# A change to a kernel

A Trainium2 kernel in raw Bass. Each change is traced through the code before it is run; then its result is given, and at the end why.

## The inputs

From the reference program:

~~~python
kernel_name = 'mk_sandwich_d2_jaxref_r4_2e6fb7'
~~~

The reference program's inputs, by name, type and shape:

~~~text
L0_attn_x: float32 [8, 1024, 256]
L0_attn_W_attn: float32 [256, 768]
L0_attn_b_attn: float32 [768]
L0_attn_W_proj: float32 [256, 256]
L0_attn_b_proj: float32 [256]
L0_ffn_w_router: float32 [256]
L0_ffn_W_qkv: float32 [768, 256]
L0_ffn_W_out: float32 [256, 256]
L0_ffn_g1: float32 [256]
L0_ffn_g2: float32 [256]
L0_ffn_W1: float32 [682, 256]
L0_ffn_W2: float32 [682, 256]
L0_ffn_W3: float32 [256, 682]
L1_attn_Wq: float32 [256, 256]
L1_attn_bq: float32 [256]
L1_attn_Wk: float32 [256, 256]
L1_attn_bk: float32 [256]
L1_attn_Wv: float32 [256, 256]
L1_attn_bv: float32 [256]
L1_attn_Wo: float32 [256, 256]
L1_attn_bo: float32 [256]
L1_attn_sample_idx: int32 [35]
L1_ffn_ln_gamma: float32 [256]
L1_ffn_ln_beta: float32 [256]
L1_ffn_fc1_q: int32 [256, 1024]
L1_ffn_fc1_scales: float32 [2, 1024]
L1_ffn_fc1_bias: float32 [1024]
L1_ffn_fc2_q: int32 [1024, 256]
L1_ffn_fc2_scales: float32 [8, 256]
L1_ffn_fc2_bias: float32 [256]
~~~

## The kernel

This version passes the check below. Parts that the changes do not touch are left out, as marked.

~~~python
import itertools
import math
from contextlib import ExitStack
import numpy as np
import concourse.bass as bass
from concourse import mybir
F32 = mybir.dt.float32
BF16 = mybir.dt.bfloat16
I32 = mybir.dt.int32
U32 = mybir.dt.uint32
ALU = mybir.AluOpType
ACT = mybir.ActivationFunctionType
AX = mybir.AxisListType
P = 128
B, T, C = 8, 1024, 256
NT = T // P
KC = C // P
H = 16
D = C // H
HC = H // KC
BANK = 512
NHALF = T // BANK
SCALE = 1.0 / math.sqrt(D)
CAP = 128
DFF = 682
FT = -(-DFF // P)
S = 35
S1 = S + 1
HU = H * S
MT = 5
MR = HU // MT
F2 = 1024
F2T = F2 // P
XS = 3
PARTS_ALL = 3
EPS_LN = 1e-5
EPS_RMS = 1e-6
NEG = -1e30
ROUNDS_C = CAP // 8
ROUNDS_E = -(-S // 8)
EARLY_B = 5
TOP_LIGHT = 8
LATE_B = B - EARLY_B
GROUPS = 2
GB = B // GROUPS
GH = GB * H
class Memory:
    def __init__(self, nc):
        self.nc = nc
        self.stack = ExitStack()
        self.sems = []
    def __enter__(self):
        self.stack.__enter__()
        return self
    def __exit__(self, *e):
        return self.stack.__exit__(*e)
    def sb(self, name, shape, dt=F32):
        return self.stack.enter_context(self.nc.sbuf_tensor(name, shape, dt))
    def sem(self, name):
        s = self.stack.enter_context(self.nc.semaphore(name))
        self.sems.append(s)
        return s
    def clear(self):
        numbers = sorted(s.num for s in self.sems)
        first = numbers[0]
        for n, number in enumerate(numbers):
            if n + 1 == len(numbers) or numbers[n + 1] != number + 1:
                self.nc.sync.sem_clear(range(first, number + 1))
                first = numbers[n + 1] if n + 1 < len(numbers) else None
        self.nc.all_engine_barrier()
def placed_in(space, table):
    out = {}
    for name, (at, shape) in table.items():
        flat = space[:, at:at + math.prod(shape)]
        letters = "abc"[:len(shape)]
        split = f"p ({' '.join(letters)}) -> p {' '.join(letters)}"
        out[name] = flat.rearrange(split, **dict(zip(letters, shape))) if len(shape) > 1 else flat
    return out
def spread(ap, axis, n):
    ap = ap.unsqueeze(axis)
    shape = list(ap.shape)
    shape[axis] = n
    return ap.to_broadcast(shape)
def over_partitions(row, n=P):
    return row.partition_broadcast(n)
BIASES = {
# ... lines 87 to 91 left out
def attention_setup(nc, io, w, ps, mem, e):
# ... lines 93 to 111 left out
    def begin_sync(sp):
        sp.dma_start(mem["x"][:, :, :], io["x"][0].rearrange("(j p) c -> p j c", p=P)).then_inc(e["x_in"], 16)
        with nc.allow_non_contiguous_dma(reason="a few columns of a bias"):
            for dst, src in loads:
                sp.dma_start(dst, src).then_inc(loaded, 16)
    def begin_gpsimd(g):
        nc.gpsimd.memset(ones[:, :], 1.0).then_inc(made, 1)
        nc.gpsimd.memset(w["ident"][:, :], 0.0).then_inc(made, 1)
        nc.gpsimd.memset(w["bdmask"][:, :, :], 1.0).then_inc(made, 1)
        nc.gpsimd.memset(w["mhalf"][:, :], -0.5)
# ... lines 122 to 143 left out
    def begin_vector(v):
        nc.vector.memset(w["zeros32"][:, :], 0.0)
        nc.vector.memset(mem["mask_q"][:, 0:BANK - P], 0.0)
        nc.vector.memset(w["zeros16"][:, :], 0.0).then_inc(zeroed, 1)
        nc.vector.memset(mem["val"][:, :, :, D:32], 0.0)
        nc.vector.memset(mem["mx"][:, :, :, :], -3e38)
        nc.vector.drain()
        nc.vector.memset(mem["val"][:, :, :, D:D + 1], 1.0)
    def setup_vector(v):
        v.wait_ge(loaded, 16 * len(loads))
        for src, dst, n in [(wqkv_raw[:, k, :], w["wqkv"][:, k, :], P) for k in range(KC)] \
# ... lines 155 to 197 left out
    def setup_tensor(pe):
        pe.wait_ge(turned, 1)
        for n in range(2 * KC):
            last = nc.tensor.matmul(ps[:, 6, n:n + 1], brot[0:1, n * P:(n + 1) * P], one[:, :],
                                    start=True, stop=True)
        last.then_inc(cols, 1)
        for k in range(KC):
            last = nc.tensor.matmul(ps[:, 5, 0:C], bvrep[:, k, :], w["wproj"][:, k, :],
                                    start=(k == 0), stop=(k == KC - 1))
        last.then_inc(rows, 1)
    return begin_sync, begin_gpsimd, begin_vector, setup_vector, setup_tensor
TABLES = {
# ... lines 210 to 214 left out
ATTENTION_WEIGHTS = {
# ... lines 216 to 218 left out
MOD_WEIGHTS = {
# ... lines 220 to 223 left out
OTHER_WEIGHTS = {
# ... lines 225 to 229 left out
LAST_WEIGHTS = {"fc1": ([P, KC, F2], F32), "fc2": ([P, F2T, C], F32)}
SPACE = 9216
IN_ATTENTION = {"x": (0, (NT, C)), "xnt": (2048, (KC, T)), "qk": (4096, (2, T)), "part": (6144, (2, PARTS_ALL * T // 2))}
IN_LATER = {
# ... lines 234 to 237 left out
IN_SPARSE = {"x": (2048, (XS * NT, C)), "xmr": (8192, (KC, P)), "vmb": (8448, (C,))}
SETS = 4
HS = H // SETS
PARTS = PARTS_ALL
Q_PARTS = (0, 0, 0, 1, 1, 2)
K_PARTS = (0, 1, 2, 0, 1, 0)
ROWS = len(Q_PARTS) * D
ROWS_M = ROWS + PARTS
SET_CHUNK = SETS // KC
PRODUCTS = len(Q_PARTS)
RUNS = (((0, 3, 0, True), (3, 2, 1, True), (5, 1, 2, True)), ((0, 3, 0, False), (3, 2, 0, False), (5, 1, 0, True)))
MU = [(hh, i, n, min(BANK, (i + 1) * P - n * BANK))
      for hh in range(HS) for i in range(NT) for n in range(NHALF) if (i + 1) * P > n * BANK]
EU = [(n, j, max(n * BANK, j * P), (n + 1) * BANK - max(n * BANK, j * P))
      for n in range(NHALF) for j in range((n + 1) * BANK // P)]
EARLY = 12
RING = (0, 1, 7)
RING_STEPS = ("max", "rows", "t1", "t2", "proj", "xt", "qk", "v", "weights", "scores", "tok")
STAGED = (
# ... lines 257 to 260 left out
TURNED = {
# ... lines 262 to 302 left out
WEIGHT_GROUPS = 20
def parts_on_vector(step):
    _, b, r, chunk, n = step
    return b == 0 and (r, n) != (1, 0)
def attention_steps():
# ... lines 308 to 311 left out
    def put(at, *steps):
        beside[at].extend(steps)
    for b in range(B):
        now, before, behind = turn * b, turn * (b - 1), turn * (b + 1)
# ... lines 316 to 398 left out
        cut = [rest[len(rest) * n // 3:len(rest) * (n + 1) // 3] for n in range(3)]
# ... lines 400 to 410 left out
    return order
def layer_stats(nc, stats, mv, tile, j):
    nc.vector.bn_stats(stats[:, j, :], tile)
    nc.vector.drain()
    return nc.vector.bn_aggr(mv[:, j, :], stats[:, j, :])
def rstd_of(nc, var, out, w, n, eps, ready, tmp, count):
    nc.gpsimd.tensor_scalar(tmp, var, eps, None, ALU.add).then_inc(ready, 1)
    nc.gpsimd.wait_ge(ready, count)
    return nc.gpsimd.tensor_tensor(out, tmp, w["mhalf"][:, 0:n], ALU.pow)
MOMENT_STEPS = 9
def rstd_and_shift(nc, stats, rstd, shift, w, mom, ready, count):
    diff, sums, spread_, square = (mom[:, n, :] for n in range(4))
    g = nc.gpsimd
    g.tensor_tensor(diff, stats[:, :, 1], stats[:, :, 4], ALU.subtract).then_inc(ready, 1)
    g.tensor_tensor(sums, stats[:, :, 1], stats[:, :, 4], ALU.add).then_inc(ready, 1)
    g.tensor_tensor(spread_, stats[:, :, 2], stats[:, :, 5], ALU.add).then_inc(ready, 1)
    g.wait_ge(ready, count + 1)
    g.tensor_tensor(square, diff, diff, ALU.mult).then_inc(ready, 1)
# ... lines 429 to 439 left out
KEEP_STEPS = 11
def kept_rows(nc, rstd, shift, w, mom, keep, ready, count):
    grow, away, scale, offset = (keep[:, n, :] for n in range(4))
    sums, var = mom[:, 1, :], mom[:, 3, :]
    g = nc.gpsimd
    g.tensor_tensor(offset, rstd, rstd, ALU.mult).then_inc(ready, 1)
    g.tensor_scalar(var, var, -EPS_LN, None, ALU.add).then_inc(ready, 1)
    g.wait_ge(ready, count + 2)
    g.tensor_scalar(offset, offset, -EPS_LN, 1.0 + EPS_LN, ALU.mult, ALU.add).then_inc(ready, 1)
    g.wait_ge(ready, count + 3)
    g.tensor_tensor(scale, offset, w["mhalf"][:, 0:NT], ALU.pow).then_inc(ready, 1)
    g.wait_ge(ready, count + 4)
    g.tensor_tensor(grow, rstd, scale, ALU.mult).then_inc(ready, 1)
    g.tensor_tensor(away, shift, scale, ALU.mult)
    g.wait_ge(ready, count + 5)
    g.tensor_scalar(grow, grow, 1.0, None, ALU.add).then_inc(ready, 1)
    g.wait_ge(ready, count + 6)
    g.tensor_tensor(var, var, grow, ALU.mult).then_inc(ready, 1)
    g.wait_ge(ready, count + 7)
    g.tensor_tensor(var, var, grow, ALU.mult).then_inc(ready, 1)
    g.wait_ge(ready, count + 8)
    g.tensor_scalar(var, var, EPS_LN, None, ALU.add).then_inc(ready, 1)
    g.wait_ge(ready, count + 9)
    g.tensor_tensor(scale, var, w["mhalf"][:, 0:NT], ALU.pow).then_inc(ready, 1)
    g.tensor_scalar(offset, sums, -0.5, None, ALU.mult)
    g.wait_ge(ready, count + 10)
    g.tensor_tensor(scale, scale, grow, ALU.mult).then_inc(ready, 1)
    g.wait_ge(ready, count + 11)
    return g.tensor_tensor(offset, offset, scale, ALU.mult)
def attention_loop(nc, io, w, ps):
    with Memory(nc) as m:
        mem = {
            "hstats": m.sb("hstats", [P, NT, 6]), "hmom": m.sb("hmom", [P, 4, NT]),
            "hrstd": m.sb("hrstd", [P, NT]), "hshift": m.sb("hshift", [P, NT]),
            "sq": m.sb("sq", [P, H, T], BF16),
            "sk": m.sb("sk", [P, H, T], BF16),
            "val": m.sb("val", [P, NT, H, 32]),
# ... lines 477 to 480 left out
            "pt": m.sb("pt", [P, 3, HS, BANK]),
            "yt": m.sb("yt", [P, SETS, T]),
            "rs": m.sb("rs", [P, 2, H]),
# ... lines 484 to 489 left out
            "junk": m.sb("junk", [P, NT, C], BF16),
# ... lines 491 to 513 left out
def attention_all(nc, io, w, ps, mem, e):
    order = attention_steps()
    numbers = {step: k for k, step in enumerate(s for s in order if s[0] in RING_STEPS)}
    filled, taken = e["bank_filled"], e["bank_taken"]
    n_eu = len(EU)
    turn = SETS * n_eu
    x, xnt, qk, part, sq, sk, val = (mem[n] for n in ("x", "xnt", "qk", "part", "sq", "sk", "val"))
    mx, nm, nmr, nmp, pt, yt = (mem[n] for n in ("mx", "nm", "nmr", "nmp", "pt", "yt"))
    att, ynt, xr = (mem[n] for n in ("att", "ynt", "xr"))
    sct, s8, top, idx, idxf = (mem[n] for n in ("sct", "s8", "top", "idx", "idxf"))
    R = HS * NT
# ... lines 525 to 533 left out
    def bank_use(step):
        return numbers[step] % len(RING), numbers[step] // len(RING)
    def halves_before(b, r, chunk, n):
        return NHALF * (KC * b + chunk) + n
    def until_taken(engine, step):
        slot, uses = bank_use(step)
        engine.wait_ge(taken[slot], uses + 1)
    def until_filled(engine, step):
        slot, uses = bank_use(step)
        engine.wait_ge(filled[slot], uses + 1)
    def until_split(engine):
        for r in range(2):
            engine.wait_ge(e["parts_ready"][r], halves_before(B - 1, r, KC - 1, NHALF - 1) + 1)
            for chunk in range(KC):
                engine.wait_ge(e["parts_out"][2 * chunk + r], 16 * len(RUNS[r]) * B)
# ... lines 549 to 554 left out
    with nc.Block() as block:
# ... lines 556 to 752 left out
                    nc.vector.tensor_copy(w["tok"][:, 0:EARLY_B], mem["tokf"][:, :])
# ... lines 754 to 805 left out
                    nc.vector.scalar_tensor_tensor(mem["junk"][:, j, :], att[:, j, :], 1.0, w["router"][:, :],
                                                   ALU.mult, ALU.mult, accum_out=w["scores"][:, b, j:j + 1])\
                        .then_inc(e["scored"], 1)
        @block.tensor
        def _(pe):
            for step in order:
# ... lines 812 to 826 left out
                elif kind == "scores":
                    mine = of_group[a[0]]
                    pe.wait_ge(e["scored"], NT * mine.stop)
                    nc.tensor.transpose(ps[0:NT * (mine.stop - mine.start), bank, 0:P],
                                        w["scores"][:, mine, :].rearrange("p b j -> p (b j)"),
                                        w["ident"][:, :]).then_inc(filled[slot], 1)
                elif kind == "tok":
                    pe.wait_ge(e["idx_ready"], 1)
                    nc.tensor.transpose(ps[:, bank, 0:EARLY_B], idxf[:, :], w["ident"][0:EARLY_B, 0:EARLY_B])\
# ... lines 836 to 848 left out
                elif kind == "rows":
                    pe.wait_ge(e["nm_ready"], nth[step] + 1)
                    nc.tensor.transpose(ps[0:R, bank, 0:P], nm[:, :, :].rearrange("p h i -> p (h i)"),
                                        w["ident"][:, :]).then_inc(filled[slot], 1)
                elif kind == "exp":
                    s, g, pair = a
# ... lines 855 to 941 left out
        def _(act):
            for step in order:
# ... lines 944 to 956 left out
                elif kind == "scores":
# ... lines 958 to 961 left out
                    rows = NT * (mine.stop - mine.start)
                    nc.scalar.copy(sct[0:rows, :], ps[0:rows, RING[slot], 0:P]).then_inc(taken[slot], 1)
                elif kind == "exp":
                    s, g, pair = a
# ... lines 966 to 972 left out
                    nc.scalar.activation(pt[:, u % 3, 2 * pair:2 * pair + 2, 0:n], ps[:, bank:bank + 2, 0:n],
                                         ACT.Exp, scale=SCALE).then_inc(e["exp_done"], 1)
                elif kind == "y_out":
                    s, half = a
                    act.wait_ge(e["av_done"], turn * b + s * n_eu + sum(1 for u in EU if u[0] <= half))
                    if b and s == 0:
                        for i in range(NT):
                            until_taken(act, ("t1", b - 1, i))
                    nc.scalar.copy(yt[:, s, half * BANK:(half + 1) * BANK], ps[:, 6, :]).then_inc(e["yt_ready"], 1)
                elif kind == "x_norm":
                    j, = a
# ... lines 984 to 1001 left out
                elif kind == "rows":
                    act.wait_ge(filled[slot], uses + 1)
                    if nth[step]:
                        act.wait_ge(e["nmp_ready"], nth[step])
                    nc.scalar.copy(nmr[:, :], ps[0:R, RING[slot], 0:P]).then_inc(taken[slot], 1)
                elif kind == "qk":
                    r, chunk, n = a
# ... lines 1009 to 1018 left out
                elif kind == "v":
                    chunk, n = a
                    act.wait_ge(filled[slot], uses + 1)
                    if b:
                        act.wait_ge(e["av_done"], turn * (b - 1) + (chunk + 1) * SET_CHUNK * n_eu)
                    nc.scalar.copy(val[:, 4 * n:4 * n + 4, chunk * HC:(chunk + 1) * HC, 0:D],
                                   ps[:, RING[slot], :].rearrange("p (j h d) -> p j h d", j=4, d=D))\
                        .then_inc(taken[slot], 1)
                elif kind == "t2":
                    i, = a
                    act.wait_ge(filled[slot], uses + 1)
                    if i >= 2:
                        until_filled(act, ("proj", b, i - 2))
                    elif b:
                        until_filled(act, ("proj", b - 1, NT - 2 + i))
                    nc.scalar.copy(ynt[:, i % 2, :, :],
                                   ps[:, RING[slot], 0:C].rearrange("p (k t) -> p k t", k=KC))\
                        .then_inc(taken[slot], 1)
PAIRS = 3
SINGLES = 2
PAIR_STEPS = ("s", "pt", "gate", "up", "xt", "q", "qt", "ms", "flip")
SINGLE_STEPS = ("hnt", "k_t", "q_t", "val", "o", "ot", "xa", "hnt2", "ff", "xst", "ks", "tok")
ROUND_BEHIND = ("ks", "q")
PERIOD = 20
PRODUCTS_AT = {
    ("hnt",): (105.5, 103.5), ("q_t",): (110, 111), ("k_t",): (112, 113), ("s", 0): (114.5, 115),
    ("s", 1): (116, 117), ("val",): (116, 115), ("pt", 0): (125, 127.5), ("pt", 1): (125.5, 126.5),
    ("o",): (133, 134.5), ("ot",): (136, 134.5), ("xa",): (138.5, 138.5), ("hnt2",): (148, 147.5),
    ("gate",): (151, 152), ("up",): (153.5, 154.5), ("ff",): (158, 158.5), ("xst",): (180.5, 177),
    ("xt", 0): (184.5, 179.5), ("xt", 1): (184.5, 181.5), ("ks",): (185.5, 185.5), ("q", 0): (188, 189),
    ("q", 1): (194.5, 195), ("qt", 0): (195.5, 192), ("qt", 1): (199, 195.5), ("ms", 0): (200, 200),
    ("ms", 1): (200.5, 200), ("ms", 2): (200.5, 200), ("ms", 3): (201, 200), ("ms", 4): (204.5, 201.5),
    ("ms", 5): (204.5, 203.5), ("ms", 7): (209.5, 211), ("ms", 6): (216.5, 217.5),
}
OTHERS_AT = {
    ("l1",): 93, ("xs",): 96, ("hn",): 98, ("pick",): 107.5, ("r1",): 111, ("exp", 0): 115.5, ("exp", 1): 117,
    ("less", 0): 117, ("less", 1): 118, ("hn2",): 144.5, ("r2",): 155, ("x2",): 165, ("xn2",): 168.5, ("r3",): 177,
    ("r4",): 181.5, ("put",): 189, ("samp",): 191.5, ("load",): 207.5, ("store_q",): 210.5,
}
RANKS_AT = (
    0, 96, 96.5, 105, 108, 114, 119.5, 124.5, 133.5, 139, 150.5, 151, 165, 167, 179.5, 188.5,
)
TOK_AT = (191, 188.5)
def integer_weights(io, w):
    quant = [(io["L1_ffn_fc1_q"][k * P:(k + 1) * P, :], io["L1_ffn_fc1_scales"][k, :], w["fc1"][:, k, :], 1)
             for k in range(KC)]
    return quant + [(io["L1_ffn_fc2_q"][n * 4 * P:(n + 1) * 4 * P, :],
                     io["L1_ffn_fc2_scales"][n * 4:(n + 1) * 4, :].rearrange("k n -> (k n)"),
                     w["fc2"][:, n * 4:(n + 1) * 4, :].rearrange("p k n -> p (k n)"), 4) for n in range(2)]
def mod_order():
    def placed(places, once):
        steps = [(PERIOD * b + at, (kind[0], b, *kind[1:])) for b in range(B) for kind, at in places.items()]
        return [step for _, step in sorted(steps + once)]
    def with_top(steps, rounds):
        out, since = [], None
        for n, step in enumerate(steps):
            out.append(step)
            measured = sum(s[0] == "ms" and s[1] < GB for s in steps[:n + 1])
            if measured == GB * NT and since is None:
                out.append(("flip", 0))
                since = 0
            elif since is not None and rounds and step[0] in ROUND_BEHIND and since < ROUNDS_E:
                out.append(("round", 0, since))
                since += 1
        return out + [("flip", 1)]
    ranks = [(at, ("rank", 0, n)) for n, at in enumerate(RANKS_AT)]
    products = placed({kind: at for kind, (at, _) in PRODUCTS_AT.items()}, [(TOK_AT[0], ("tok", 0))])
    others = placed(OTHERS_AT | {kind: at for kind, (_, at) in PRODUCTS_AT.items()}, ranks + [(TOK_AT[1], ("tok", 0))])
    others.insert(others.index(("k_t", 0)) + 1, ("prepare", 0))
    for n in range(4):
        others.insert(others.index(("r4", n + 2)) + 1, ("unpack", n))
    return with_top(products, False), with_top(others, True)
def top_round(nc, w, group, n, numbered):
    ms, top, idx, num = (w[f"{name}{group}"] for name in ("ms", "top", "idx", "num"))
# ... lines 1093 to 1095 left out
    nc.vector.drain()
    nc.vector.max_index(idx[:, t8], top[:, t8], ms[:, :])
    nc.vector.drain()
    if n < ROUNDS_E - 1:
        nc.vector.match_replace(ms[:, :], top[:, t8], ms[:, :], -3e38)
        return
    nc.vector.tensor_copy(num[:, :], idx[:, :])
    nc.vector.drain()
    nc.vector.tensor_scalar(num[:, :], num[:, :], float(H), w["first"][0:GH, group:group + 1], ALU.mult, ALU.add)
    nc.vector.drain()
    nc.vector.tensor_copy(idx[:, :], num[:, :]).then_inc(numbered, 1)
def top_rows_of(io, group):
    return io["top_rows"][group * GB:(group + 1) * GB].rearrange("b (h u) -> (b h) u", u=S)
def mod_loop(nc, io, w, ps):
    with Memory(nc) as m:
        mem = {
            "xg": m.sb("xg", [P, 4, C]), "xs": m.sb("xs", [P, 3, C]), "hn": m.sb("hn", [P, 2, C]),
            "hnt": m.sb("hnt", [P, 2, KC, P]), "qt": m.sb("cqt", [P, 2, KC, P]), "kbd": m.sb("kbd", [P, KC, HC, P]),
            "val": m.sb("cval", [P, 2, H, D + 1]), "sm": m.sb("sm", [P, H, P]), "smx": m.sb("smx", [P, 2, H]),
            "pt": m.sb("cpt", [P, H, P]), "rs": m.sb("crs", [P, 2, H]), "o": m.sb("co", [P, 2, C]),
            "ot": m.sb("cot", [P, 2, KC, P]), "xa": m.sb("xa", [P, 3, C]), "junk": m.sb("cjunk", [P, 2, C]),
            "ss": m.sb("ss", [P, 2]), "hn2": m.sb("hn2", [P, 2, C]), "hnt2": m.sb("hnt2", [P, 2, KC, P]),
            "gate": m.sb("gate", [P, 2, FT, P]), "xp": m.sb("xp", [P, 2, C]), "x2s": m.sb("x2s", [P, 2, C]),
            "xn2s": m.sb("xn2s", [P, 2, C]),
            "stats": m.sb("cstats", [P, 3, 2, 6]), "mv": m.sb("cmv", [P, 3, 2, 2]), "var": m.sb("cvar", [P, 5, 2]),
            "scale": m.sb("cscale", [P, 5, 2]),
            "xn": m.sb("cxn", [P, 2, NT, C]), "sx": m.sb("sx", [S, 2, C]), "xst": m.sb("xst", [P, 2, KC, S]),
            "ksbd": m.sb("ksbd", [P, 2, KC, HC, S]), "xnt": m.sb("cxnt", [P, KC, T]), "q": m.sb("cq", [P, NT, C]),
            "qtt": m.sb("qtt", [P, KC, T]),
            "s8": m.sb("cs8", [LATE_B, T]), "top": m.sb("ctop", [LATE_B, CAP]), "idx": m.sb("cidx", [LATE_B, CAP], U32),
            "idxf": m.sb("cidxf", [LATE_B, CAP]), "tokf": m.sb("ctokf", [P, LATE_B]),
            "sidx": m.sb("sidx", [S, 1], I32), "sidxf": m.sb("sidxf", [S, 1]), "sampf": m.sb("sampf", [S, B]),
        }
        names = """l1_stat l1_step l1_rstd l1_rms hn_ready xa_ss rms_step rms_ready hn2_ready
            l2_stat l2_step l2_rstd l3_stat l3_step l3_rstd chosen ksbd_ready q_stored xnt_stored top_ready top_stored
            codes_in unpacked biases_in sample_in scores_in prepared idx_ready tok_ready""".split()
        e = {n: m.sem("c_" + n) for n in names}
        for name in ("picked", "x2_put", "xn2_put", "loaded", "sampled", "less_ready", "exp_done"):
            e[name] = [m.sem(f"c_{name}{n}") for n in range(2)]
        e["pair_filled"] = [m.sem(f"c_pair_filled{n}") for n in range(PAIRS)]
        e["pair_taken"] = [m.sem(f"c_pair_taken{n}") for n in range(PAIRS)]
        e["single_filled"] = [m.sem(f"c_single_filled{n}") for n in range(SINGLES)]
        e["single_taken"] = [m.sem(f"c_single_taken{n}") for n in range(SINGLES)]
        mod_all(nc, io, w, ps, mem, e)
        m.clear()
def mod_all(nc, io, w, ps, mem, e):
    products, others = mod_order()
    pair_number = {step: k for k, step in enumerate(s for s in products if s[0] in PAIR_STEPS)}
    single_number = {step: k for k, step in enumerate(s for s in products if s[0] in SINGLE_STEPS)}
    (xg, xs, hn, hnt, qt, kbd, val, sm, smx, pt, rs, o, ot, xa, junk, ss, hn2, hnt2, gate, xp, x2s, xn2s, stats, mv, var,
     scale, xn, sx, xst, ksbd, xnt, q, qtt) = (mem[n] for n in """xg xs hn hnt qt kbd val sm smx pt rs o ot xa junk ss
        hn2 hnt2 gate xp x2s xn2s stats mv var scale xn sx xst ksbd xnt q qtt""".split())
    s8, top, idx, idxf, tokf, sidx, sidxf, sampf = (mem[n] for n in "s8 top idx idxf tokf sidx sidxf sampf".split())
    x1_rows, x2_rows, xn2_rows = (io[n].rearrange("b t c -> (b t) c") for n in ("x1", "x2", "xn2"))
    def use(step):
        if step[0] in PAIR_STEPS:
            slot, uses = pair_number[step] % PAIRS, pair_number[step] // PAIRS
            return e["pair_filled"][slot], e["pair_taken"][slot], uses
        slot, uses = single_number[step] % SINGLES, single_number[step] // SINGLES
        return e["single_filled"][slot], e["single_taken"][slot], uses
    def bank(step):
        if step[0] in PAIR_STEPS:
            slot = pair_number[step] % PAIRS
            return ps[:, 2 * slot:2 * slot + 2, :]
        return ps[:, 2 * PAIRS + single_number[step] % SINGLES, :]
    def until_filled(engine, *step):
        filled, _, uses = use(step)
        engine.wait_ge(filled, uses + 1)
    def until_taken(engine, *step):
        _, taken, uses = use(step)
        engine.wait_ge(taken, uses + 1)
    def until_measured(engine, group):
        numbers = [pair_number["ms", b, j] for b in range(group * GB, (group + 1) * GB) for j in range(NT)]
        for slot in range(PAIRS):
            engine.wait_ge(e["pair_taken"][slot], max(n for n in numbers if n % PAIRS == slot) // PAIRS + 1)
    def rows_of(tok, b):
        return bass.IndirectOffsetOnAxis(ap=tok[:, b:b + 1], axis=0)
    quant = integer_weights(io, w)
    with nc.Block() as block:
        @block.sync
        def _(sp):
# ... lines 1177 to 1192 left out
            for step in others:
# ... lines 1194 to 1201 left out
                elif kind == "store_q":
                    until_taken(sp, "xt", b, 0)
                    until_taken(sp, "xt", b, 1)
                    sp.dma_start(io["xnt"][b].rearrange("p (k t) -> p k t", k=KC), xnt[:, :, :]).then_inc(e["xnt_stored"], 16)
                    until_taken(sp, "q", b, 0)
                    until_taken(sp, "q", b, 1)
# ... lines 1208 to 1217 left out
        def _(g):
            for step in others:
# ... lines 1220 to 1257 left out
                elif kind == "r3":
# ... lines 1259 to 1261 left out
                    g.wait_ge(e["l2_step"], b + 1)
                    nc.gpsimd.tensor_tensor(scale[:, 3, two], var[:, 3, two], w["mhalf"][:, 0:1], ALU.pow)\
                        .then_inc(e["l2_rstd"], 1)
                elif kind == "r4":
                    g.wait_ge(e["l3_stat"], b + 1)
                    nc.gpsimd.tensor_scalar(var[:, 4, two], mv[:, 2, b % 2, 1:2], EPS_LN, None, ALU.add)\
                        .then_inc(e["l3_step"], 1)
                    g.wait_ge(e["l3_step"], b + 1)
                    nc.gpsimd.tensor_tensor(scale[:, 4, two], var[:, 4, two], w["mhalf"][:, 0:1], ALU.pow)\
                        .then_inc(e["l3_rstd"], 1)
                elif kind == "put":
                    g.wait_ge(e["chosen"], b + 1)
                    nc.gpsimd.indirect_dma_start(xn2_rows, rows_of(w["tok"], b), xn2s[:, b % 2, :], None)\
                        .then_inc(e["xn2_put"][b % 2], 16)
                    nc.gpsimd.indirect_dma_start(x2_rows, rows_of(w["tok"], b), x2s[:, b % 2, :], None)\
                        .then_inc(e["x2_put"][b % 2], 16)
                elif kind == "samp":
                    g.wait_ge(e["prepared"], 1)
                    g.wait_ge(e["xn2_put"][b % 2], 16 * (b // 2 + 1))
                    if b >= 2:
                        until_filled(g, "xst", b - 2)
                    nc.gpsimd.indirect_dma_start(sx[:, b % 2, :], None, xn2_rows, rows_of(w["samp"], b))\
                        .then_inc(e["sampled"][b % 2], 16)
        @block.vector
        def _(v):
            def moments(row, src, which):
                nc.vector.bn_stats(stats[:, which, row, :], src)
                nc.vector.drain()
                return nc.vector.bn_aggr(mv[:, which, row, :], stats[:, which, row, :])
            nc.vector.memset(val[:, :, :, D:D + 1], 1.0)
            for step in others:
                kind, b, a = step[0], step[1], step[2:]
                r = b % 2
                if kind in PAIR_STEPS or kind in SINGLE_STEPS:
                    filled, taken, uses = use(step)
                    src = bank(step)
                if kind == "flip":
                    v.wait_ge(filled, uses + 1)
                    nc.vector.tensor_copy(w[f"ms{b}"][:, :].rearrange("g (n t) -> g n t", n=NHALF), src[0:GH, :, :])\
                        .then_inc(taken, 1)
                elif kind == "round":
                    top_round(nc, w, b, a[0], e["top_ready"])
                elif kind == "prepare":
                    v.wait_ge(e["sample_in"], 16)
                    nc.vector.tensor_copy(sidxf[:, :], sidx[:, :])
                    nc.vector.tensor_scalar(w["centre"][:, :], w["ident"][0:S, 0:S], -1.0 / S, None, ALU.add)
                    nc.vector.drain()
                    nc.vector.tensor_scalar(sampf[:, :], w["base"][0:S, :], sidxf[:, 0:1], None, ALU.add)
# ... lines 1310 to 1327 left out
                elif kind == "tok":
# ... lines 1329 to 1331 left out
                    nc.vector.drain()
                    nc.vector.tensor_copy(w["tok"][:, EARLY_B:B], tokf[:, :]).then_inc(e["tok_ready"], 1)
                elif kind == "l1":
                    v.wait_ge(e["picked"][r], 16 * (b // 2 + 1))
                    moments(r, xg[:, b % 4, :], 0).then_inc(e["l1_stat"], 1)
                elif kind == "xs":
                    v.wait_ge(e["l1_rstd"], b + 1)
# ... lines 1339 to 1347 left out
                elif kind == "k_t":
# ... lines 1349 to 1352 left out
                    for k in range(KC):
                        last = nc.vector.tensor_tensor(kbd[:, k, :, :], spread(src[:, k * P:(k + 1) * P], 1, HC),
                                                       w["bdmask"][:, :, 0:1].to_broadcast([P, HC, P]), ALU.mult)
                    last.then_inc(taken, 1)
                elif kind == "s":
                    n, = a
                    v.wait_ge(filled, uses + 1)
                    if b:
                        until_filled(v, "pt", b - 1, n)
                    nc.vector.scalar_tensor_tensor(sm[:, HC * n:HC * (n + 1), :],
                                                   src.rearrange("p two (h k) -> p (two h) k", k=P), SCALE,
                                                   spread(w["mask_f32"][:, :], 1, HC), ALU.mult, ALU.add)\
                        .then_inc(taken, 1)
                elif kind == "less":
                    n, = a
                    heads = slice(HC * n, HC * (n + 1))
                    nc.vector.drain()
                    if b >= 2:
                        v.wait_ge(e["exp_done"][n], b - 1)
                    nc.vector.tensor_reduce(smx[:, r, heads], sm[:, heads, :], AX.X, ALU.max, negate=True)\
                        .then_inc(e["less_ready"][n], 1)
                elif kind == "pt" and a[0] == 1:
                    v.wait_ge(filled, uses + 1)
                    if b:
                        until_filled(v, "o", b - 1)
                    nc.vector.tensor_copy(pt[:, HC:H, :], src.rearrange("p two (h k) -> p (two h) k", k=P))\
                        .then_inc(taken, 1)
                elif kind == "o":
                    v.wait_ge(filled, uses + 1)
                    if b >= 2:
                        until_filled(v, "ot", b - 2)
                    of_heads = src[:, 0:H * (D + 1)].rearrange("p (h d) -> p h d", d=D + 1)
                    nc.vector.reciprocal(rs[:, r, :], of_heads[:, :, D])
                    nc.vector.drain()
                    nc.vector.tensor_tensor(o[:, r, :].rearrange("p (h d) -> p h d", d=D), of_heads[:, :, 0:D],
                                            spread(rs[:, r, :], 2, D), ALU.mult).then_inc(taken, 1)
                elif kind == "xa":
                    v.wait_ge(filled, uses + 1)
                    nc.vector.tensor_tensor(xa[:, b % 3, :], src[:, 0:C], xs[:, b % 3, :], ALU.add).then_inc(taken, 1)
                    nc.vector.drain()
                    nc.vector.scalar_tensor_tensor(junk[:, r, :], xa[:, b % 3, :], 1.0, xa[:, b % 3, :], ALU.mult,
                                                   ALU.mult, accum_out=ss[:, r:r + 1]).then_inc(e["xa_ss"], 1)
                elif kind == "hn2":
                    v.wait_ge(e["rms_ready"], b + 1)
                    if b >= 2:
                        until_filled(v, "hnt2", b - 2)
                    nc.vector.scalar_tensor_tensor(hn2[:, r, :], xa[:, b % 3, :], scale[:, 2, r:r + 1], w["g2"],
                                                   ALU.mult, ALU.mult).then_inc(e["hn2_ready"], 1)
                elif kind == "up":
                    v.wait_ge(filled, uses + 1)
                    until_taken(v, "gate", b)
                    nc.vector.tensor_tensor(gate[:, r, :, :],
                                            src.rearrange("p two (f t) -> p (two f) t", t=P)[:, 0:FT, :],
                                            gate[:, r, :, :], ALU.mult).then_inc(taken, 1)
                elif kind == "ff":
                    v.wait_ge(filled, uses + 1)
                    nc.vector.tensor_tensor(xp[:, r, :], src[:, 0:C], xa[:, b % 3, :], ALU.add).then_inc(taken, 1)
                    nc.vector.drain()
                    moments(r, xp[:, r, :], 1).then_inc(e["l2_stat"], 1)
                elif kind == "x2":
                    v.wait_ge(e["l2_rstd"], b + 1)
                    nc.vector.tensor_scalar(xp[:, r, :], xp[:, r, :], mv[:, 1, r, 0:1], scale[:, 3, r:r + 1],
                                            ALU.subtract, ALU.mult)
                    nc.vector.drain()
# ... lines 1417 to 1419 left out
                    nc.vector.drain()
                    moments(r, x2s[:, r, :], 2).then_inc(e["l3_stat"], 1)
                elif kind == "xn2":
                    v.wait_ge(e["l3_rstd"], b + 1)
# ... lines 1424 to 1451 left out
        def _(pe):
            def turn(src, into):
                for k in range(KC):
                    last = nc.tensor.transpose(into[:, k * P:(k + 1) * P], src[:, k * P:(k + 1) * P], w["ident"][:, :])
                return last
            def turn_tiles(src, n, into):
                for k in range(KC):
                    for t in range(4):
                        last = nc.tensor.transpose(into[:, k, t * P:(t + 1) * P],
                                                   src[:, 4 * n + t, k * P:(k + 1) * P], w["ident"][:, :])
                return last
            for step in products:
# ... lines 1464 to 1471 left out
                    last = nc.tensor.transpose(into[:, 0:LATE_B], idxf[:, :], w["ident"][0:LATE_B, 0:LATE_B])
# ... lines 1473 to 1480 left out
                elif kind in ("q_t", "k_t"):
                    until_taken(pe, "hnt", b)
                    at0 = C * (kind == "k_t")
                    for cc in range(KC):
                        for k in range(KC):
                            last = nc.tensor.matmul(into[:, cc * P:(cc + 1) * P],
                                                    w["mod_wqkv"][:, k, at0 + cc * P:at0 + (cc + 1) * P],
                                                    hnt[:, r, k, :], start=(k == 0), stop=(k == KC - 1))
                elif kind == "val":
                    for k in range(KC):
                        last = nc.tensor.matmul(into[:, 0:C], hnt[:, r, k, :], w["mod_wqkv"][:, k, 2 * C:3 * C],
                                                start=(k == 0), stop=(k == KC - 1))
                elif kind == "s":
                    n, = a
                    until_taken(pe, "q_t", b)
                    until_taken(pe, "k_t", b)
                    for half in range(2):
                        last = nc.tensor.matmul(into[:, half, :], qt[:, r, n, :],
                                                kbd[:, n, 4 * half:4 * half + 4, :].rearrange("p h t -> p (h t)"),
                                                start=True, stop=True)
                elif kind == "pt":
                    n, = a
                    pe.wait_ge(e["exp_done"][n], b + 1)
                    for h in range(HC):
                        last = nc.tensor.transpose(into[:, h // 4, h % 4 * P:(h % 4 + 1) * P], sm[:, HC * n + h, :],
                                                   w["ident"][:, :])
                elif kind == "o":
                    until_taken(pe, "val", b)
                    until_taken(pe, "pt", b, 0)
                    until_taken(pe, "pt", b, 1)
                    for h in range(H):
                        last = nc.tensor.matmul(into[:, h * (D + 1):(h + 1) * (D + 1)], pt[:, h, :], val[:, r, h, :],
                                                start=True, stop=True)
                elif kind == "ot":
                    until_taken(pe, "o", b)
                    last = turn(o[:, r, :], into)
                elif kind == "xa":
                    until_taken(pe, "ot", b)
                    for k in range(KC):
                        last = nc.tensor.matmul(into[:, 0:C], ot[:, r, k, :], w["mod_wout"][:, k, :],
                                                start=(k == 0), stop=(k == KC - 1))
                elif kind == "hnt2":
                    pe.wait_ge(e["hn2_ready"], b + 1)
                    last = turn(hn2[:, r, :], into)
                elif kind in ("gate", "up"):
                    until_taken(pe, "hnt2", b)
                    wt = w["mod_w1"] if kind == "gate" else w["mod_w2"]
                    for f in range(FT):
                        for k in range(KC):
                            last = nc.tensor.matmul(into[:, f // 4, (f % 4) * P:(f % 4 + 1) * P],
                                                    wt[:, k, f * P:(f + 1) * P], hnt2[:, r, k, :],
                                                    start=(k == 0), stop=(k == KC - 1))
                elif kind == "ff":
                    until_taken(pe, "up", b)
                    for f in range(FT):
                        last = nc.tensor.matmul(into[:, 0:C], gate[:, r, f, :], w["mod_w3"][:, f, :],
                                                start=(f == 0), stop=(f == FT - 1))
                elif kind == "xst":
                    pe.wait_ge(e["sampled"][r], 16 * (b // 2 + 1))
                    for k in range(KC):
                        last = nc.tensor.matmul(into[:, k * S:(k + 1) * S], sx[:, r, k * P:(k + 1) * P],
                                                w["centre"][:, :], start=True, stop=True)
                elif kind == "ks":
                    until_taken(pe, "xst", b)
                    for cc in range(KC):
                        for k in range(KC):
# ... lines 1547 to 1574 left out
        def _(act):
            def chunks(into, src):
                return nc.scalar.copy(into, src[:, 0:C].rearrange("p (k t) -> p k t", k=KC))
            for step in others:
                kind, b, a = step[0], step[1], step[2:]
                r = b % 2
                if kind in PAIR_STEPS or kind in SINGLE_STEPS:
                    filled, taken, uses = use(step)
                    src = bank(step)
                if kind == "hnt":
                    act.wait_ge(filled, uses + 1)
                    if b >= 2:
                        for reader in ("k_t", "q_t", "val"):
                            until_filled(act, reader, b - 2)
                    chunks(hnt[:, r, :, :], src).then_inc(taken, 1)
                elif kind == "q_t":
                    act.wait_ge(filled, uses + 1)
                    if b >= 2:
                        until_filled(act, "s", b - 2, 0)
                        until_filled(act, "s", b - 2, 1)
                    chunks(qt[:, r, :, :], src).then_inc(taken, 1)
                elif kind == "val":
                    act.wait_ge(filled, uses + 1)
                    if b >= 2:
                        until_filled(act, "o", b - 2)
                    nc.scalar.copy(val[:, r, :, 0:D], src[:, 0:C].rearrange("p (h d) -> p h d", d=D)).then_inc(taken, 1)
                elif kind == "exp":
                    n, = a
                    act.wait_ge(e["less_ready"][n], b + 1)
                    for h in range(HC * n, HC * (n + 1)):
                        last = nc.scalar.activation(sm[:, h, :], sm[:, h, :], ACT.Exp, bias=smx[:, r, h:h + 1])
                    last.then_inc(e["exp_done"][n], 1)
                elif kind == "pt" and a[0] == 0:
                    act.wait_ge(filled, uses + 1)
                    if b:
                        until_filled(act, "o", b - 1)
                    nc.scalar.copy(pt[:, 0:HC, :], src.rearrange("p two (h k) -> p (two h) k", k=P)).then_inc(taken, 1)
                elif kind == "ot":
                    act.wait_ge(filled, uses + 1)
                    if b >= 2:
                        until_filled(act, "xa", b - 2)
                    chunks(ot[:, r, :, :], src).then_inc(taken, 1)
                elif kind == "hnt2":
                    act.wait_ge(filled, uses + 1)
                    if b >= 2:
                        until_filled(act, "gate", b - 2)
                        until_filled(act, "up", b - 2)
                    chunks(hnt2[:, r, :, :], src).then_inc(taken, 1)
                elif kind == "gate":
                    act.wait_ge(filled, uses + 1)
                    if b >= 2:
                        until_filled(act, "ff", b - 2)
                    nc.scalar.activation(gate[:, r, :, :], src.rearrange("p two (f t) -> p (two f) t", t=P)[:, 0:FT, :],
                                         ACT.Silu).then_inc(taken, 1)
                elif kind == "xst":
                    act.wait_ge(filled, uses + 1)
                    if b >= 2:
                        until_filled(act, "ks", b - 2)
                    nc.scalar.copy(xst[:, r, :, :], src[:, 0:KC * S].rearrange("p (k s) -> p k s", s=S))\
                        .then_inc(taken, 1)
                elif kind == "xt":
                    n, = a
                    act.wait_ge(filled, uses + 1)
                    if b:
                        until_filled(act, "q", b - 1, n)
                        act.wait_ge(e["xnt_stored"], 16 * b)
                    nc.scalar.copy(xnt[:, :, n * BANK:(n + 1) * BANK], src).then_inc(taken, 1)
                elif kind == "qt":
                    n, = a
                    act.wait_ge(filled, uses + 1)
                    if b:
                        until_filled(act, "ms", b - 1, 4 * n + 3)
                    nc.scalar.copy(qtt[:, :, n * BANK:(n + 1) * BANK], src).then_inc(taken, 1)
HALF = HU // KC
BLOCKS = [(0, 0), (1, 0), (2, 0), (2, 1), (3, 1), (4, 1)]
SIDE = len(BLOCKS) // KC
def chunks_of(mt):
    return [k for k in range(KC) if mt * MR < (k + 1) * HALF and (mt + 1) * MR > k * HALF]
def mixed(a, b):
    out, done = [], 0
    for n, step in enumerate(a):
        out.append(step)
        upto = len(b) * (n + 1) // len(a)
        out += b[done:upto]
        done = upto
    return out
QUERIES_LATE = 2
def prob_order():
    tiles = range(NT)
    def of(b, kind, *ranges):
        return [(kind, b, *i) for i in itertools.product(*ranges)]
# ... lines 1666 to 1707 left out
        mem = {
            "at": m.sb("eat", [MR, B, MT], U32),
            "qg": m.sb("eqg", [MR, MT, D]), "qx": m.sb("eqx", [MR, MT, C]), "own": m.sb("eown", [MR, MT, H]),
            "xnt": m.sb("exnt", [P, 2, KC, T]), "kt": m.sb("ekt", [P, KC, T]), "vv": m.sb("evv", [P, NT, C]),
            "xmean": m.sb("exmean", [P, KC]),
            "qbd": m.sb("qbd", [P, KC, HU]), "obd": m.sb("obd", [P, KC, HU]),
# ... lines 1714 to 1738 left out
def prob_all(nc, io, w, ps, mem, e):
# ... lines 1740 to 1747 left out
    def tokens(name, n):
        return io[name][n].rearrange("(j p) c -> p j c", p=P)
    with nc.Block() as block:
        @block.sync
        def _(sp):
            with nc.allow_non_contiguous_dma(reason="row numbers as columns"):
                sp.dma_start(at[:, 0, :], io["top_rows"][0].rearrange("(m r) -> r m", r=MR)).then_inc(e["first_at_in"], 16)
                sp.dma_start(xnt[:, 0, :, :], io["xnt"][0].rearrange("p (k t) -> p k t", k=KC)).then_inc(e["xnt_in"][0], 16)
                sp.dma_start(at[:, 1:GB, :], io["top_rows"][1:GB].rearrange("b (m r) -> r b m", r=MR))\
                    .then_inc(e["at_in"], 16)
# ... lines 1758 to 1796 left out
        def _(g):
# ... lines 1798 to 1805 left out
            for step in order:
# ... lines 1807 to 1838 left out
                elif kind == "x3_stat" and a[0] == NT - 1:
                    g.wait_ge(e["x3_stat"], b + 1)
                    tmp, one, both = mem["xtmp"][:, :], mem["xrstd"][:, :], mem["nrstd"][:, :]
                    var = xmv[:, :, 1]
                    nc.gpsimd.tensor_scalar(tmp, var, EPS_LN, None, ALU.add).then_inc(e["x3_step"], 1)
                    g.wait_ge(e["x3_step"], 6 * b + 1)
                    nc.gpsimd.tensor_tensor(one, tmp, w["mhalf"][:, 0:NT], ALU.pow).then_inc(e["x3_step"], 1)
                    g.wait_ge(e["x3_step"], 6 * b + 2)
                    nc.gpsimd.tensor_tensor(tmp, one, one, ALU.mult).then_inc(e["x3_step"], 1)
                    g.wait_ge(e["x3_step"], 6 * b + 3)
                    nc.gpsimd.tensor_tensor(tmp, tmp, var, ALU.mult).then_inc(e["x3_step"], 1)
                    g.wait_ge(e["x3_step"], 6 * b + 4)
                    nc.gpsimd.tensor_scalar(tmp, tmp, EPS_LN, None, ALU.add).then_inc(e["x3_step"], 1)
# ... lines 1852 to 1985 left out
            def turned(src, bank, n, k, full):
                for t in range(4):
                    last = nc.tensor.transpose(ps[:, bank, t * P:(t + 1) * P],
                                               src[:, 4 * n + t, k * P:(k + 1) * P], w["ident"][:, :])
                last.then_inc(e[full], 1)
# ... lines 1991 to 2136 left out
        def _(act):
            for step in order:
# ... lines 2139 to 2168 left out
                elif kind == "cxt":
                    n, k = a
                    act.wait_ge(e["cxt_full"], NHALF * KC * b + KC * n + k + 1)
                    nc.scalar.copy(cxt[:, k, n * BANK:(n + 1) * BANK], ps[:, 4 * n + k, :]).then_inc(e["cxt_ready"], 1)
                elif kind == "ht":
                    n, k = a
# ... lines 2175 to 2187 left out
def build_program(nc, io):
    io["stacks"] = nc.dram_tensor("scratch_stacks", (2 * KC, PRODUCTS, P, T), BF16, kind="Internal").ap()
    io["top_rows"] = nc.dram_tensor("scratch_top_rows", (B, HU), U32, kind="Internal").ap()
    io["xnt"] = nc.dram_tensor("scratch_xnt", (B, P, KC * T), F32, kind="Internal").ap()
    io["ctx"] = nc.dram_tensor("scratch_ctx", (B, T, C), F32, kind="Internal").ap()
    with Memory(nc) as m:
        ps = m.stack.enter_context(nc.psum_tensor("ps", [P, 8, BANK], F32))
# ... lines 2195 to 2205 left out
_INS = ['L0_attn_x', 'L0_attn_W_attn', 'L0_attn_b_attn', 'L0_attn_W_proj', 'L0_attn_b_proj', 'L0_ffn_w_router',
# ... lines 2207 to 2210 left out
_SCRATCH = {"parts": ((2 * KC, PARTS, P, T), BF16), "nm_parts": ((PARTS, HS * NT, P), BF16),
# ... lines 2212 to 2214 left out
def kernel(**inputs):
# ... lines 2216 to 2223 left out
    io = {name: nc.dram_tensor("in_" + name, a.shape, mybir.dt.from_np(a.dtype), kind="ExternalInput").ap()
          for name, a in arrays.items()}
    io["x"] = io["L0_attn_x"]
    for name, (shape, dt) in _SCRATCH.items():
        io[name] = nc.dram_tensor("scratch_" + name, shape, dt, kind="Internal").ap()
    io["out"] = nc.dram_tensor("out_0_dram", (B, T, C), F32, kind="ExternalOutput").ap()
# ... lines 2230 to 2233 left out
~~~

## The check

Each version is built for the chip and then run in the instruction-level simulator with its race detector on. The run must end, and the outputs must be finite and agree with the reference within bounds. A version can fail by a data race, a semaphore race, a deadlock, NaN or inf, wrong values, a read of memory that it has not written, or a refusal by the build. The simulator fills memory that was never written with NaN and refuses most reads of bytes that still belong to an earlier tile. The race detector takes semaphore waits and drains, with what follows from them, as order. Queue order serves between TensorE's matmuls and transposes, except in the row-tile case below; on another engine it does not order a compute instruction's write after an earlier compute instruction's read, whatever the distance. It also counts as data races, when nothing orders them, two engines on one PSUM bank and 32-partition quadrant, reads included; two matmuls from different row tiles of one tiling mode into one bank and quadrant; and two Pool instructions in which different Q7 cores both read or both write the same 16 partitions, the cores being counted from each operand's start partition. A wait on an engine's compute instruction covers its earlier compute instructions. Most reads of SBUF or PSUM bytes last written under another tensor's name are refused, padding included.

## Change 1, to the kernel above

~~~diff
--- before.py
+++ after.py
@@ -1037,13 +1037,13 @@
 PAIRS = 3
 SINGLES = 2
 PAIR_STEPS = ("s", "pt", "gate", "up", "xt", "q", "qt", "ms", "flip")
-SINGLE_STEPS = ("hnt", "k_t", "q_t", "val", "o", "ot", "xa", "hnt2", "ff", "xst", "ks", "tok")
+SINGLE_STEPS = ("hnt", "k_t", "q_t", "val", "o", "ob", "ot", "xa", "hnt2", "ff", "xst", "ks", "tok")
 ROUND_BEHIND = ("ks", "q")
 PERIOD = 20
 PRODUCTS_AT = {
     ("hnt",): (105.5, 103.5), ("q_t",): (110, 111), ("k_t",): (112, 113), ("s", 0): (114.5, 115),
     ("s", 1): (116, 117), ("val",): (116, 115), ("pt", 0): (125, 127.5), ("pt", 1): (125.5, 126.5),
-    ("o",): (133, 134.5), ("ot",): (136, 134.5), ("xa",): (138.5, 138.5), ("hnt2",): (148, 147.5),
+    ("o",): (133, 134), ("ob",): (134.5, 134.5), ("ot",): (136, 134.5), ("xa",): (138.5, 138.5), ("hnt2",): (148, 147.5),
     ("gate",): (151, 152), ("up",): (153.5, 154.5), ("ff",): (158, 158.5), ("xst",): (180.5, 177),
     ("xt", 0): (184.5, 179.5), ("xt", 1): (184.5, 181.5), ("ks",): (185.5, 185.5), ("q", 0): (188, 189),
     ("q", 1): (194.5, 195), ("qt", 0): (195.5, 192), ("qt", 1): (199, 195.5), ("ms", 0): (200, 200),
@@ -1111,7 +1111,7 @@
         mem = {
             "xg": m.sb("xg", [P, 4, C]), "xs": m.sb("xs", [P, 3, C]), "hn": m.sb("hn", [P, 2, C]),
             "hnt": m.sb("hnt", [P, 2, KC, P]), "qt": m.sb("cqt", [P, 2, KC, P]), "kbd": m.sb("kbd", [P, KC, HC, P]),
-            "val": m.sb("cval", [P, 2, H, D + 1]), "sm": m.sb("sm", [P, H, P]), "smx": m.sb("smx", [P, 2, H]),
+            "val": m.sb("cval", [P, 2, H, 2 * D]), "ob": m.sb("cob", [P, 2, BANK]), "sm": m.sb("sm", [P, H, P]), "smx": m.sb("smx", [P, 2, H]),
             "pt": m.sb("cpt", [P, H, P]), "rs": m.sb("crs", [P, 2, H]), "o": m.sb("co", [P, 2, C]),
             "ot": m.sb("cot", [P, 2, KC, P]), "xa": m.sb("xa", [P, 3, C]), "junk": m.sb("cjunk", [P, 2, C]),
             "ss": m.sb("ss", [P, 2]), "hn2": m.sb("hn2", [P, 2, C]), "hnt2": m.sb("hnt2", [P, 2, KC, P]),
@@ -1142,8 +1142,8 @@
     products, others = mod_order()
     pair_number = {step: k for k, step in enumerate(s for s in products if s[0] in PAIR_STEPS)}
     single_number = {step: k for k, step in enumerate(s for s in products if s[0] in SINGLE_STEPS)}
-    (xg, xs, hn, hnt, qt, kbd, val, sm, smx, pt, rs, o, ot, xa, junk, ss, hn2, hnt2, gate, xp, x2s, xn2s, stats, mv, var,
-     scale, xn, sx, xst, ksbd, xnt, q, qtt) = (mem[n] for n in """xg xs hn hnt qt kbd val sm smx pt rs o ot xa junk ss
+    (xg, xs, hn, hnt, qt, kbd, val, sm, smx, pt, rs, o, ob, ot, xa, junk, ss, hn2, hnt2, gate, xp, x2s, xn2s, stats, mv, var,
+     scale, xn, sx, xst, ksbd, xnt, q, qtt) = (mem[n] for n in """xg xs hn hnt qt kbd val sm smx pt rs o ob ot xa junk ss
         hn2 hnt2 gate xp x2s xn2s stats mv var scale xn sx xst ksbd xnt q qtt""".split())
     s8, top, idx, idxf, tokf, sidx, sidxf, sampf = (mem[n] for n in "s8 top idx idxf tokf sidx sidxf sampf".split())
     x1_rows, x2_rows, xn2_rows = (io[n].rearrange("b t c -> (b t) c") for n in ("x1", "x2", "xn2"))
@@ -1288,7 +1288,7 @@
                 nc.vector.bn_stats(stats[:, which, row, :], src)
                 nc.vector.drain()
                 return nc.vector.bn_aggr(mv[:, which, row, :], stats[:, which, row, :])
-            nc.vector.memset(val[:, :, :, D:D + 1], 1.0)
+            nc.vector.memset(val[:, :, :, D:2 * D], 1.0)
             for step in others:
                 kind, b, a = step[0], step[1], step[2:]
                 r = b % 2
@@ -1377,11 +1377,11 @@
                         until_filled(v, "o", b - 1)
                     nc.vector.tensor_copy(pt[:, HC:H, :], src.rearrange("p two (h k) -> p (two h) k", k=P))\
                         .then_inc(taken, 1)
-                elif kind == "o":
+                elif kind == "ob":
                     v.wait_ge(filled, uses + 1)
                     if b >= 2:
                         until_filled(v, "ot", b - 2)
-                    of_heads = src[:, 0:H * (D + 1)].rearrange("p (h d) -> p h d", d=D + 1)
+                    of_heads = src.rearrange("p (h d) -> p h d", d=2 * D)
                     nc.vector.reciprocal(rs[:, r, :], of_heads[:, :, D])
                     nc.vector.drain()
                     nc.vector.tensor_tensor(o[:, r, :].rearrange("p (h d) -> p h d", d=D), of_heads[:, :, 0:D],
@@ -1509,10 +1509,15 @@
                     until_taken(pe, "pt", b, 0)
                     until_taken(pe, "pt", b, 1)
                     for h in range(H):
-                        last = nc.tensor.matmul(into[:, h * (D + 1):(h + 1) * (D + 1)], pt[:, h, :], val[:, r, h, :],
-                                                start=True, stop=True)
+                        at0 = 2 * D * (h % 4)
+                        last = nc.tensor.matmul(into[at0:at0 + 2 * D, h // 4 * P:(h // 4 + 1) * P], val[:, r, h, :],
+                                                pt[:, h, :], start=True, stop=True, skip_group_check=True)
+                elif kind == "ob":
+                    until_taken(pe, "o", b)
+                    for n in range(H // 4):
+                        last = nc.tensor.transpose(into[:, n * P:(n + 1) * P], ob[:, r, n * P:(n + 1) * P], w["ident"][:, :])
                 elif kind == "ot":
-                    until_taken(pe, "o", b)
+                    until_taken(pe, "ob", b)
                     last = turn(o[:, r, :], into)
                 elif kind == "xa":
                     until_taken(pe, "ot", b)
@@ -1609,6 +1614,11 @@
                     if b:
                         until_filled(act, "o", b - 1)
                     nc.scalar.copy(pt[:, 0:HC, :], src.rearrange("p two (h k) -> p (two h) k", k=P)).then_inc(taken, 1)
+                elif kind == "o":
+                    act.wait_ge(filled, uses + 1)
+                    if b >= 2:
+                        until_filled(act, "ob", b - 2)
+                    nc.scalar.copy(ob[:, r, :], src).then_inc(taken, 1)
                 elif kind == "ot":
                     act.wait_ge(filled, uses + 1)
                     if b >= 2:
~~~

### Trace

1. The diff, hunk by hunk.
- `SINGLE_STEPS` gains `"ob"`, which renumbers the two single banks (6 and 7).
- `PRODUCTS_AT`: `("o",)` goes from (133, 134.5) to (133, 134). `("ob",): (134.5, 134.5)` is new. The first number is the place in `products` (PE), the second in `others` (the remaining engines).
- `val` widens to `[P, 2, H, 2 * D]`, that is 32 per head. New buffer `ob`, `[P, 2, BANK]`, named `cob`.
- The unpack tuple gains `ob`.
- The memset of ones covers columns `D:2 * D`.
- The vector branch `"o"` becomes `"ob"` and reads heads 32 wide.
- PE `"o"` puts `val` as stationary, with outputs at partitions `at0:at0 + 2 * D`. PE `"ob"` is new and transposes. PE `"ot"` now waits on `"ob"`.
- ACT gains an `"o"` branch that copies the bank into `ob[:, r, :]`.

2. Is the arithmetic of the new product right? For head h, `val[:, r, h, :]` is [128 keys, 32] and `pt[:, h, :]` is [128 keys, 128 queries], so the output is [32, 128]. h=0 goes to partitions 0:32, columns 0:128. h=6 goes to partitions 64:96, columns 128:256. h=15 goes to partitions 96:128, columns 384:512. The sixteen outputs tile the [128, 512] bank exactly. Transposing block n puts head 4n+i, element d at column 128n + 32i + d = 32h + d, which is what `src.rearrange("p (h d) -> p h d", d=2 * D)` expects. Column D holds the sum of the exponentials, since the ones are there. Values agree.

3. Do the sixteen matmuls collide in PSUM? All contract over 128 partitions, so the row tile is the same and only the column tile changes. The Trainium skill's PSUM page says that different column tiles may use one bank on disjoint partitions, and that `first_mm` clears bits, not data, over a bank and the quadrants written. Head 4's `start=True` in quadrant 0 clears head 0's bits, but head 0 is complete and is never accumulated further. Its data stays. For these 32-partition outputs, a start of 0, 32, 64 or 96 is a legal column tile.

4. Are all bytes written before they are read? `val[..., D:2 * D]` comes from the vector memset ahead of the loop. PE `"o"` waits for `until_taken(pe, "pt", b, 1)`, a vector increment after that memset. `val[..., 0:D]` comes from ACT, closed by `until_taken(pe, "val", b)`. All of `ob[:, r, :]` is written by ACT from a full bank, and PE `"ob"` waits on `until_taken(pe, "o", b)`.

5. Are the reuses of `ob` and `o` guarded? ACT `"o"` at b >= 2 waits `until_filled(act, "ob", b - 2)`, the last reader of that half. The vector `"ob"` waits for the `"ot"` of b - 2. `pt` is rewritten after `until_filled(..., "o", b - 1)`, still its only reader. These hold.

6. Does `others` keep o, ob, ot in order? For one b the places are 134, 134.5 and 134.5. The tie sorts by the tuple, and "ob" < "ot". `products` has 133, 134.5, 136. Each engine sees the three in order within one b.

7. The takers of `"o"` moved from the vector engine to ACT, and PE now has a wait on that taker in the middle. Does ACT reach `"o"` without needing something that PE issues after `"ob"`? The steps of other b that surround it, by `PERIOD * b + at`:
- PE, b=3: `("o", 3)` at 60+133 = 193; `("ob", 3)` at 60+134.5 = 194.5; `("ot", 3)` at 196.
- ACT: `("o", 3)` at 60+134 = 194.
- `("qt", 0): (195.5, 192)` with b=0: PE at 195.5, ACT at 192.

So PE has o(3), ob(3), qt(0, 0), ot(3), while ACT has qt(0, 0) before o(3).

8. Following the waits there. ACT at `("qt", 0, 0)` executes `act.wait_ge(filled, uses + 1)`, where `filled` is the pair semaphore of that very use; it needs PE's qt(0, 0). PE is in program order and has ob(3) at 194.5 before qt(0, 0) at 195.5. ob(3) executes `until_taken(pe, "o", 3)`, whose increment is `nc.scalar.copy(ob[:, r, :], src).then_inc(taken, 1)` on ACT. That copy is at 194, behind ACT's qt(0, 0) at 192.

PE ob(3) therefore waits for ACT o(3), which is behind ACT qt(0, 0), which waits for PE qt(0, 0), which is behind PE ob(3). That is a cycle.

9. Could an earlier fill satisfy ACT's qt wait? The count `uses + 1` on a slot is reached only by that slot's use number `uses`, and uses of a slot are issued in `products` order. qt(0, 0) is its own fill. Could the order be changed by `with_top`? It only appends flips and rounds after existing steps; the inserts of `prepare` and `unpack` do not reorder either. Part of PE's loop is left out, among it the head and the qt branch, but its iteration `for step in products` is printed.

10. Was the cycle absent before? Previously `"o"` was taken by the vector engine at 194.5, and the only ACT step of that chain was ot(3), at PE 196 behind qt(0, 0) at 195.5. ACT's qt(0, 0) at 192 could then be filled first. The new PE wait at 194.5, in front of 195.5, is what closes the loop.

11. Do earlier trips reach it? For b=0, o sits at PE 133 and ACT 134; qt of b = -3 does not exist. b=1 and b=2 likewise have no qt beside them. b=3 is the first meeting, and it recurs for b=4 to 7 with qt(1) to qt(4).

12. Weighing. Values, PSUM tiling and buffer reuse close. The cycle at b=3 holds on every schedule, because both queues are in order and the two waits are printed. No earlier race was found in the added accesses. The forecast is that the run stops in the second phase, with PE at ob(3) and ACT at qt(0, 0) waiting on each other.

Verdict before the run: it deadlocks (chance of passing: 3 in 100).

### Result

The version deadlocked.

~~~text
DeadlockException: Deadlock detected!
simulate(): machine quiescent with 21 timeline(s) still parked — deadlock:
  core 0 I-20940: parked on SemWait { wait: SyncWait { sync_type: semaphore, id: 212, ant_name: Some("c_pair_taken1"), wait_mode: sem_ge_imm, wait_value: Some(9), wait_reg: None }, receive_overhead_ns: 0 }
  core 0 I-21158: parked on SemWait { wait: SyncWait { sync_type: semaphore, id: 170, ant_name: Some("c_xa_ss"), wait_mode: sem_ge_imm, wait_value: Some(4), wait_reg: None }, receive_overhead_ns: 35 }
  core 0 I-21660: parked on SemWait { wait: SyncWait { sync_type: semaphore, id: 214, ant_name: Some("c_single_filled0"), wait_mode: sem_ge_imm, wait_value: Some(21), wait_reg: None }, receive_overhead_ns: 11 }
  core 0 I-22685: parked on SemWait { wait: SyncWait { sync_type: semaphore, id: 217, ant_name: Some("c_single_taken1"), wait_mode: sem_ge_imm, wait_value: Some(20), wait_reg: None }, receive_overhead_ns: 29 }
[cut]
~~~

## Trying a fix

Steps 7 and 8 found this cycle: `c_single_taken1` at 20 is PE's ob(3) waiting for o(3). The vector engine's ob(3) waits for `c_single_filled0` at 21, which holds up q(0, 1), hence `c_pair_taken1` at 9. ACT's line is cut.

~~~diff
--- before.py
+++ after.py
@@ -1044,5 +1044,5 @@
     ("hnt",): (105.5, 103.5), ("q_t",): (110, 111), ("k_t",): (112, 113), ("s", 0): (114.5, 115),
     ("s", 1): (116, 117), ("val",): (116, 115), ("pt", 0): (125, 127.5), ("pt", 1): (125.5, 126.5),
-    ("o",): (133, 134), ("ob",): (134.5, 134.5), ("ot",): (136, 134.5), ("xa",): (138.5, 138.5), ("hnt2",): (148, 147.5),
+    ("o",): (133, 134), ("ob",): (136, 135.5), ("ot",): (136, 134.5), ("xa",): (138.5, 138.5), ("hnt2",): (148, 147.5),
     ("gate",): (151, 152), ("up",): (153.5, 154.5), ("ff",): (158, 158.5), ("xst",): (180.5, 177),
     ("xt", 0): (184.5, 179.5), ("xt", 1): (184.5, 181.5), ("ks",): (185.5, 185.5), ("q", 0): (188, 189),
~~~

PE now issues qt(0, 0) at 195.5 before ob(3) at 196, so ACT can reach o(3). The tie keeps ob before ot. PE's qt(0, 0) reuses the pair slot of up(2), taken at 194.5; the vector's ob(3) at 195.5 now follows that, q(0, 1) and s(4, 0), avoiding a second cycle. The single ring closes in the recount. Left-out waits and a race past the old stop remain the risk. Chance of passing: 88 in 100.

The patched version passed the check.

The run confirms that the cycle is gone and that no second fault shows. The patch cures the fault: both places of `("ob",)` move, and the product layout stays. PE and the vector engine now reach `"ob"` later among the neighbouring trips. The second number was not tested alone; its reason, PE's wait for the slot of up(2), rests on left-out lines. The patched version was not run on a chip.

## Why change 1 failed

The rule comes from the code: each engine runs its own list in order, so a wait can be met only if nothing ahead of the awaited increment, on its own engine, needs work issued behind that wait, directly or through another engine. Before the change `"o"` was taken on the vector engine and PE's `"ot"` stood behind `("qt", 0)`, so ACT's wait could be met. The Trainium skill's PSUM page calls ScalarE strict FIFO and matmuls program-ordered, so a chip would hang too (not run).

The trace in hindsight. The forecast of a deadlock was right, and steps 7 and 8 decided it. Step 9 admitted that PE's qt branch was left out; ACT's qt branch with its wait, PE's `ob` branch and both orders are printed, so the cycle did not depend on that left-out branch. The result settles that the run stops at b=3; the recurrence at b=4 to 7 in step 11 was not reached. The patched version keeps the product layout that steps 2 to 5 judged sound, and its pass agrees with them.

To carry over. When a step is added to per-engine orders sorted by hand-set places, or its taker moves to another engine, shift the places by `PERIOD` and check every wait against neighbouring trips: whatever precedes the taker on its engine must not need, directly or through another engine, work issued after that wait.
